# A change to a kernel

A Trainium2 kernel in Tile for eight cores. Each change is traced through the code before it is run; then its result is given, and at the end why.

## The inputs

From the reference program:

~~~python
kernel_name = 'mk_xattn_seq_d1_seqx_r4_8824ba'
~~~

The reference program's inputs, by name, type and shape, before any split over the cores:

~~~text
x: bfloat16 [8, 512, 320]
ctx_2048: bfloat16 [8, 64, 512]
fside_S_0: bfloat16 [512]
L0_xattn_W_q: bfloat16 [320, 320]
L0_xattn_W_k: bfloat16 [512, 320]
L0_xattn_W_v: bfloat16 [512, 320]
L0_xattn_W_k_ip: bfloat16 [512, 320]
L0_xattn_W_v_ip: bfloat16 [512, 320]
L0_xattn_W_out: bfloat16 [320, 320]
L0_xattn_b_out: bfloat16 [320]
~~~

## The kernel

This version passes the check below.

~~~python
import numpy as np
import ml_dtypes
from concourse import mybir
from concourse.libnrt import PhysicalAddress, logical_to_physical_core_id
from concourse.kernels.custom_comms.operand import get_peer_info
ET = mybir.EngineType
AF = mybir.ActivationFunctionType
ALU = mybir.AluOpType
AX = mybir.AxisListType
BF = mybir.dt.bfloat16
F32 = mybir.dt.float32
H, DH, T, NIP = 20, 16, 60, 4
NPAIR = H // 2
C = 320
E = 512
NJ = 4
def input_shard_spec():
    return {
        "x": (("core_a", "core_b", "hbm"), None, None),
        "ctx_2048": (("core_a", "core_b", "hbm"), None, None),
    }
def _consts():
    p = np.arange(128)
    ident = np.eye(128)
    mask8 = (p[:, None] // 16 == np.arange(8)[None, :]).astype(np.float32)
    maskA = ((p[:, None] // 16) % 2 == np.arange(2)[None, :]).astype(np.float32)
    maskV = ((p[:, None] // 64 == np.arange(2)[None, :]) & (p[:, None] % 64 < T)).astype(np.float32)
    maskG = ((p[:, None] // 64 == p[None, :] // 64) & (p[:, None] % 64 < T) & (p[None, :] % 64 < T)).astype(np.float32)
    sel = np.zeros((4, 32, 3, 2, 64), np.float32)
    for g in range(4):
        for c in range(3 if g < 2 else 2):
            for i in range(2):
                sel[g, g * 6 + c * 2 + i, c, i, :T] = 1.0
    a = np.concatenate([ident, mask8, maskA, maskV], 1).astype(ml_dtypes.bfloat16)
    b = np.concatenate([maskG, sel.reshape(128, 384)], 1).astype(ml_dtypes.bfloat16)
    return a, b
def kernel(tc, ins, outs):
    nc = tc.nc
    out = outs[0]
    x, ctx, fs = ins["x"], ins["ctx_2048"], ins["fside_S_0"]
    Wq, Wk, Wv = ins["L0_xattn_W_q"], ins["L0_xattn_W_k"], ins["L0_xattn_W_v"]
    Wki, Wvi, Wo, bo = (ins["L0_xattn_W_k_ip"], ins["L0_xattn_W_v_ip"], ins["L0_xattn_W_out"], ins["L0_xattn_b_out"])
    ca, cs = _consts()
    ca_d = nc.inline_tensor(ca, name="ca_const")
    cs_d = nc.inline_tensor(cs, name="cs_const")
    with (
        tc.sbuf_pool(name="cst", bufs=1) as cp,
        tc.sbuf_pool(name="wk", bufs=4) as wp,
        tc.psum_pool(name="ps", bufs=3) as pp,
        tc.psum_pool(name="pq", bufs=2) as pq,
        tc.psum_pool(name="pu", bufs=2) as pu,
    ):
        def ct(shape, name, dt=BF):
            return cp.tile(shape, dt, name=name)
        def bank(dt=F32, name="bank", t="s"):
            pool = {"a": pp, "s": pq, "u": pu}[t]
            return pool.tile([128, 512 if dt == F32 else 1024], dt, name=name, tag=t)
        xs = [ct([128, 2, 384], f"xs{h}") for h in range(2)]
        cx = ct([64, E], "cx")
        wq = ct([128, 3, 384], "wq")
        wk = ct([128, 4, 384], "wk_")
        wv = ct([128, 4, C], "wv")
        wki = ct([128, 4, 384], "wki")
        wvi = ct([128, 4, 384], "wvi")
        wo = ct([128, 3, C], "wo")
        wf = ct([128, C], "wf")
        cst = ct([128, 140], "cst")
        cst2 = ct([128, 512], "cst2")
        fmb = ct([128, NJ], "fmb")
        fm = ct([128, NJ], "fm", F32)
        ident = cst[:, 0:128]
        mask8 = cst[:, 128:136]
        maskA = cst[:, 136:138]
        maskV = cst[:, 138:140]
        maskG = cst2[:, 0:128]
        sel = cst2[:, 128:512].rearrange("p (c m) -> p c m", c=3)
        with tc.manual_schedule(engines={ET.PE, ET.DVE, ET.Activation, ET.Pool, ET.SP}):
            xv = x[0].rearrange("(p j) c -> p j c", j=NJ)
            nc.sync.dma_start(out=cst[:], in_=ca_d[:, :])
            nc.scalar.dma_start(out=wk[:, :, 0:C], in_=Wk.rearrange("(k p) c -> p k c", p=128))
            nc.sync.dma_start(out=cx[:], in_=ctx[0])
            nc.sync.dma_start(out=xs[0][:, :, 0:C], in_=xv[:, 0:2, :])
            nc.sync.dma_start(out=wq[:, 0:2, 0:C], in_=Wq[0:256, :].rearrange("(k p) c -> p k c", p=128))
            nc.sync.dma_start(out=wq[0:64, 2, 0:C], in_=Wq[256:320, :])
            nc.scalar.dma_start(out=cst2[:], in_=cs_d[:, :])
            nc.sync.dma_start(out=wv[:], in_=Wv.rearrange("(k p) c -> p k c", p=128))
            nc.sync.dma_start(out=xs[1][:, :, 0:C], in_=xv[:, 2:4, :])
            nc.sync.dma_start(out=wki[:, :, 0:C], in_=Wki.rearrange("(k p) c -> p k c", p=128))
            nc.sync.dma_start(out=wvi[:, :, 0:C], in_=Wvi.rearrange("(k p) c -> p k c", p=128))
            nc.sync.dma_start(out=fmb[:], in_=fs.rearrange("(p j) -> p j", j=NJ))
            nc.sync.dma_start(out=wo[:, 0:2, :], in_=Wo[0:256, :].rearrange("(k p) c -> p k c", p=128))
            nc.sync.dma_start(out=wo[0:64, 2, :], in_=Wo[256:320, :])
            nc.scalar.preload_act_table_set("natural_log_exp_and_others")
            warm = ct([128, 512], "warm")
            nc.vector.memset(warm[:], 0.0)
            wb = bank(name="wb")
            for _ in range(8):
                nc.tensor.matmul(wb[:], lhsT=warm[:, 0:128], rhs=warm[:], start=True, stop=True)
            for h in range(2):
                nc.vector.memset(xs[h][:, :, C:384], 0.0)
            nc.vector.memset(wq[:, :, C:384], 0.0)
            nc.vector.memset(wq[64:128, 2, :], 0.0)
            nc.vector.memset(wk[:, :, C:384], 0.0)
            m = ct([128, NJ, 32], "m")
            nc.vector.memset(m[:], 0.0)
            oxt = [ct([128, 384], f"oxt{j}") for j in range(NJ)]
            oxi = [ct([128, 128], f"oxi{j}") for j in range(NJ)]
            nc.gpsimd.memset(wki[:, :, C:384], 0.0)
            nc.gpsimd.memset(wvi[:, :, C:384], 0.0)
            nc.gpsimd.memset(wo[64:128, 2, :], 0.0)
            nc.gpsimd.memset(wf[:], 0.0)
            nc.gpsimd.dma_start(out=wf[80:81, :], in_=bo[None, :])
            ones = ct([128, 128], "ones")
            nc.gpsimd.memset(ones[:], 1.0)
            for j in range(NJ):
                nc.vector.memset(oxt[j][:, C:384], 0.0)
                nc.vector.memset(oxi[j][:, 80:128], 0.0)
                nc.vector.memset(oxi[j][:, 80:81], 1.0)
            kb = ct([128, 3, 2, 64], "kb")
            ctp = bank(BF, "ctp", "u")
            for k in range(4):
                nc.tensor.transpose(ctp[:, k * 64:(k + 1) * 64], cx[:, k * 128:(k + 1) * 128], ident[0:64, 0:64])
            cT = ct([128, 4, 2, 64], "cT")
            ctv = ctp[:, 0:256].rearrange("p (k t) -> p k t", k=4)
            nc.vector.tensor_copy(cT[:, :, 0, :], ctv)
            nc.scalar.copy(cT[:, :, 1, :], ctv)
            xT = [ct([128, 3, 128], f"xT{j}") for j in range(NJ)]
            qT = [ct([128, 3, 128], f"qT{j}") for j in range(NJ)]
            def x_transpose(j, eng):
                tp = bank(BF, "xtp", "u")
                for c in range(3):
                    nc.tensor.transpose(tp[:, c * 128:(c + 1) * 128], xs[j // 2][:, j % 2, c * 128:(c + 1) * 128], ident)
                dst = xT[j][:].rearrange("p c s -> p (c s)")
                if eng == "v":
                    nc.vector.tensor_copy(dst, tp[:, 0:384])
                else:
                    nc.scalar.copy(dst, tp[:, 0:384])
            def q_proj(j):
                qp = bank(name="qp", t="u")
                for c in range(3):
                    for k in range(3):
                        nc.tensor.matmul(qp[:, c * 128:(c + 1) * 128], lhsT=wq[:, k, c * 128:(c + 1) * 128], rhs=xT[j][:, k, :], start=(k == 0), stop=(k == 2))
                nc.scalar.copy(qT[j][:].rearrange("p c s -> p (c s)"), qp[:, 0:384])
            def scores_max(j, pair):
                g0 = 2 * pair
                sx = [bank(name="sx", t="a") for _ in range(2)]
                for c in range(3 if g0 == 0 else 2):
                    for g in (g0, g0 + 1):
                        nc.tensor.matmul(sx[g - g0][:, c * 128:(c + 1) * 128], lhsT=qT[j][32 * g:32 * g + 32, c, :],
                                         rhs=kb[32 * g:32 * g + 32, c], start=True, stop=True, tile_position=(32 * g, 0))
                nh = 6 if g0 == 0 else 4
                for g in (g0, g0 + 1):
                    nc.vector.tensor_reduce(
                        out=m[:, j, g * 6:g * 6 + nh],
                        in_=sx[g - g0][:, 0:nh * 64].rearrange("p (h t) -> p h t", t=64)[:, :, 0:T],
                        axis=AX.X, op=ALU.max, negate=True)
            nb = pu.tile([128, 512], F32, name="nb", tag="nb", bufs=1)
            def n2(j):
                return nb[:, j * H:(j + 1) * H]
            def ipS(j):
                return nb[:, 80 + j * 80:160 + j * 80]
            PT, UU = {}, {}
            MT = {}
            def max_t(j):
                mtp = bank(BF, "mtp")
                for g in range(4):
                    nc.tensor.transpose(mtp[32 * g:32 * g + 32, 0:128], m[:, j, :], ident)
                mT = wp.tile([128, 128], BF, name="mT")
                nc.scalar.copy(mT[:], mtp[:, 0:128])
                MT[j] = mT
                PT[j] = []
            def expo(j, pair):
                g0 = 2 * pair
                mT = MT[j]
                sts = [bank(name="st") for _ in range(2)]
                nc_ = 3 if g0 == 0 else 2
                for c in range(nc_):
                    for s_ in range(2):
                        for g in (g0, g0 + 1):
                            rows = slice(32 * g, 32 * g + 32)
                            dst = sts[g - g0][:, c * 128:(c + 1) * 128]
                            if s_ == 0:
                                nc.tensor.matmul(dst, lhsT=sel[rows, c, :], rhs=mT[rows, :], start=True, stop=False, tile_position=(32 * g, 0))
                            else:
                                nc.tensor.matmul(dst, lhsT=kb[rows, c], rhs=qT[j][rows, c, :], start=False, stop=True, tile_position=(32 * g, 0))
                for g in (g0, g0 + 1):
                    n = nc_ * 128
                    pt = wp.tile([128, 384], BF, name=f"pt{g}")
                    nc.scalar.activation(pt[:, 0:n], sts[g - g0][:, 0:n], AF.Exp, scale=0.25)
                    PT[j].append(pt)
            def values(j, offload):
                u = pu.tile([128, 512], F32, name="u", tag="u", bufs=2)
                UU[j] = u
                for g in range(4):
                    n = 384 if g < 2 else 256
                    pt = PT[j][g]
                    yp = bank(name="yp", t="a")
                    nc.tensor.matmul(yp[:, 0:n], lhsT=g2[:], rhs=pt[:, 0:n], start=True, stop=True)
                    py = wp.tile([128, 384], BF, name=f"py{g}", bufs=3)
                    if offload and g == 3:
                        ys = wp.tile([128, 256], BF, name="ys", bufs=2)
                        nc.scalar.copy(ys[:], yp[:, 0:n])
                        nc.gpsimd.tensor_tensor(out=py[:, 0:n], in0=ys[:], in1=pt[:, 0:n], op=ALU.mult)
                    else:
                        nc.vector.tensor_tensor(out=py[:, 0:n], in0=yp[:, 0:n], in1=pt[:, 0:n], op=ALU.mult)
                    for c in range(3 if g < 2 else 2):
                        pr = 4 * c + g
                        nc.tensor.matmul(u[:, pr * 42:(pr + 1) * 42], lhsT=pt[:, c * 128:(c + 1) * 128], rhs=vb[:, pr], start=True, stop=True)
                    PT[j][g] = (pt, py)
            def norms(j):
                for g in range(4):
                    for c in range(3 if g < 2 else 2):
                        pr = 4 * c + g
                        nc.tensor.matmul(nb[:, j * H + 2 * pr:j * H + 2 * pr + 2], lhsT=PT[j][g][1][:, c * 128:(c + 1) * 128], rhs=maskV, start=True, stop=True)
            def ip_scores(j):
                for c in range(3):
                    nn = 32 if c < 2 else 16
                    nc.tensor.matmul(nb[:, 80 + j * 80 + 32 * c:80 + j * 80 + 32 * c + nn], lhsT=qT[j][:, c, :],
                                     rhs=kip[:, c].rearrange("p h n -> p (h n)")[:, 0:nn], start=True, stop=True)
            kip = ct([128, 3, 8, 4], "kip")
            vip = ct([128, 3, 8, 4], "vip")
            def ip_proj(w, dst, nm):
                ip = bank(name="ip", t="u")
                for c in range(3):
                    for k in range(4):
                        nc.tensor.matmul(ip[:, c * 4:(c + 1) * 4], lhsT=w[:, k, c * 128:(c + 1) * 128], rhs=cT[:, k, 0, T:64], start=(k == 0), stop=(k == 3))
                sm = ct([128, 12], nm)
                nc.scalar.copy(sm[:], ip[:, 0:12])
                nc.gpsimd.tensor_tensor(
                    out=dst[:],
                    in0=sm[:].rearrange("p (c n) -> p c n", c=3).unsqueeze(2).to_broadcast([128, 3, 8, 4]),
                    in1=mask8.unsqueeze(1).unsqueeze(3).to_broadcast([128, 3, 8, 4]),
                    op=ALU.mult)
            os_ = [ct([128, C], f"o{j}") for j in range(NJ)]
            W, F, EE = {}, {}, {}
            def fin_a(j):
                uv = UU[j][:, 0:420].rearrange("p (h e) -> p h e", e=21)
                w0 = wp.tile([128, H], F32, name="w0")
                nc.scalar.activation(w0[:], uv[:, :, 16], AF.Square, scale=1e-12)
                nc.vector.tensor_tensor(out=w0[:], in0=n2(j), in1=w0[:], op=ALU.max)
                w1 = wp.tile([128, H], F32, name="w1")
                nc.scalar.activation(w1[:], w0[:], AF.Ln)
                nc.scalar.activation(w1[:], w1[:], AF.Exp, scale=-0.5)
                W[j] = w1
            def text_out(j, offload):
                uv = UU[j][:, 0:420].rearrange("p (h e) -> p h e", e=21)
                rec = wp.tile([128, H], F32, name="rec")
                nc.vector.reciprocal(rec[:], uv[:, :, 16])
                dst = oxt[j][:, 0:C].rearrange("p (h d) -> p h d", d=DH)
                rb = rec[:].unsqueeze(2).to_broadcast([128, H, DH])
                if offload:
                    us = wp.tile([128, H, DH], F32, name="us", bufs=2)
                    nc.scalar.copy(us[:], uv[:, :, 0:DH])
                    nc.gpsimd.tensor_tensor(out=dst, in0=us[:], in1=rb, op=ALU.mult)
                else:
                    nc.vector.tensor_tensor(out=dst, in0=uv[:, :, 0:DH], in1=rb, op=ALU.mult)
            def fin_b(j):
                uv = UU[j][:, 0:420].rearrange("p (h e) -> p h e", e=21)
                f = wp.tile([128, H, NIP], F32, name="f")
                fv = f[:].rearrange("p h n -> p (h n)")
                nc.vector.tensor_tensor(out=f[:], in0=uv[:, :, 17:21], in1=W[j][:].unsqueeze(2).to_broadcast([128, H, NIP]), op=ALU.mult)
                nc.vector.scalar_tensor_tensor(out=fv, in0=ipS(j), scalar=0.25, in1=fv, op0=ALU.mult, op1=ALU.add)
                mx = wp.tile([128, H], F32, name="mx")
                nc.vector.tensor_reduce(out=mx[:], in_=f[:], axis=AX.X, op=ALU.max)
                nc.vector.tensor_tensor(out=f[:], in0=f[:], in1=mx[:].unsqueeze(2).to_broadcast([128, H, NIP]), op=ALU.subtract)
                e = wp.tile([128, H, NIP], F32, name="e")
                nc.scalar.activation(e[:], f[:], AF.Exp)
                EE[j] = e
            def fin_c(j):
                e = EE[j]
                se = wp.tile([128, H], F32, name="se")
                nc.vector.tensor_reduce(out=se[:], in_=e[:], axis=AX.X, op=ALU.add)
                nc.vector.reciprocal(se[:], se[:])
                nc.vector.scalar_tensor_tensor(
                    out=oxi[j][:, 0:80].rearrange("p (h n) -> p h n", n=NIP), in0=e[:],
                    scalar=fm[:, j:j + 1],
                    in1=se[:].unsqueeze(2).to_broadcast([128, H, NIP]), op0=ALU.mult, op1=ALU.mult)
            OT = {}
            def out_a(j):
                otp = bank(BF, "otp")
                for k in range(3):
                    nc.tensor.transpose(otp[:, k * 128:(k + 1) * 128], oxt[j][:, k * 128:(k + 1) * 128], ident)
                oT = wp.tile([128, 4, 128], BF, name="oT")
                nc.scalar.copy(oT[:, 0:3].rearrange("p k s -> p (k s)"), otp[:, 0:384])
                fp = bank(name="fp", t="a")
                for k in range(3):
                    nc.tensor.matmul(fp[:, 0:C], lhsT=oT[:, k, :], rhs=wo[:, k, :], start=(k == 0), stop=False)
                OT[j] = (oT, fp)
            def out_b(j):
                oT, fp = OT[j]
                otp = bank(BF, "otp2")
                nc.tensor.transpose(otp[:, 0:128], oxi[j][:], ident)
                nc.scalar.copy(oT[:, 3], otp[:, 0:128])
                for c in range(3):
                    w_ = 128 if c < 2 else 64
                    nc.tensor.matmul(fp[:, c * 128:c * 128 + w_], lhsT=xT[j][:, c, :], rhs=ident[:, 0:w_], start=False, stop=False)
                nc.tensor.matmul(fp[:, 0:C], lhsT=oT[:, 3, :], rhs=wf[:], start=False, stop=True)
                nc.scalar.copy(os_[j][:], fp[:, 0:C])
            x_transpose(0, "v")
            kp = bank(name="kp", t="u")
            for c in range(3):
                for k in range(4):
                    nc.tensor.matmul(kp[:, c * 64:(c + 1) * 64], lhsT=wk[:, k, c * 128:(c + 1) * 128], rhs=cT[:, k, 0, :], start=(k == 0), stop=(k == 3))
            nc.vector.tensor_tensor(
                out=kb[:],
                in0=kp[:, 0:192].rearrange("p (c t) -> p c t", c=3).unsqueeze(2).to_broadcast([128, 3, 2, 64]),
                in1=maskA.unsqueeze(1).unsqueeze(3).to_broadcast([128, 3, 2, 64]),
                op=ALU.mult)
            nc.vector.memset(kb[:, :, :, T:64], 0.0)
            q_proj(0)
            x_transpose(1, "v")
            x_transpose(2, "v")
            x_transpose(3, "v")
            scores_max(0, 0)
            q_proj(1)
            scores_max(0, 1)
            q_proj(2)
            scores_max(1, 0)
            max_t(0)
            q_proj(3)
            scores_max(1, 1)
            expo(0, 0)
            gp = bank(name="gp", t="u")
            for k in range(4):
                nc.tensor.matmul(gp[:, 0:128], lhsT=cT[:, k], rhs=cT[:, k], start=(k == 0), stop=(k == 3))
            gs = ct([128, 128], "gs", F32)
            nc.scalar.copy(gs[:], gp[:, 0:128])
            sqc = ct([128, 4, 4], "sqc")
            nc.gpsimd.tensor_tensor(out=sqc[:], in0=cT[:, :, 0, T:64], in1=cT[:, :, 0, T:64], op=ALU.mult)
            g2 = ct([128, 128], "g2")
            nc.gpsimd.tensor_tensor(out=g2[:], in0=gs[:], in1=maskG, op=ALU.mult)
            np_ = bank(name="np_", t="u")
            for k in range(4):
                nc.tensor.matmul(np_[:, 0:4], lhsT=ones[:], rhs=sqc[:, k, :], start=(k == 0), stop=(k == 3))
            rn = ct([128, 4], "rn", F32)
            rn2 = ct([128, 4], "rn2", F32)
            nc.vector.tensor_scalar(rn[:], np_[:, 0:4], 1e-24, 4.0, ALU.max, ALU.mult)
            expo(0, 1)
            nc.scalar.activation(rn[:], rn[:], AF.Ln)
            nc.scalar.activation(rn2[:], rn[:], AF.Exp, scale=-0.5)
            vp = bank(name="vp", t="u")
            for k in range(4):
                nc.tensor.matmul(vp[:, 0:C], lhsT=cT[:, k], rhs=wv[:, k, :], start=(k == 0), stop=(k == 3))
            vs = ct([128, C], "vs")
            nc.scalar.copy(vs[:], vp[:, 0:C])
            vb = ct([128, NPAIR, 2, 21], "vb")
            nc.gpsimd.tensor_tensor(
                out=vb[:, :, :, 0:DH],
                in0=vs[:].rearrange("p (a i d) -> p a i d", a=NPAIR, i=2),
                in1=maskV.unsqueeze(1).unsqueeze(3).to_broadcast([128, NPAIR, 2, DH]),
                op=ALU.mult)
            nc.gpsimd.tensor_copy(vb[:, :, :, 16], maskV.unsqueeze(1).to_broadcast([128, NPAIR, 2]))
            tn = ct([128, 2, 4], "tn", F32)
            rt = ct([128, 4], "rt", F32)
            nc.gpsimd.tensor_tensor(out=rt[:], in0=gs[:, T:64], in1=rn2[:], op=ALU.mult)
            nc.gpsimd.tensor_tensor(
                out=tn[:], in0=rt[:].unsqueeze(1).to_broadcast([128, 2, 4]),
                in1=maskV.unsqueeze(2).to_broadcast([128, 2, 4]), op=ALU.mult)
            nc.gpsimd.tensor_copy(vb[:, :, :, 17:21], tn[:].unsqueeze(1).to_broadcast([128, NPAIR, 2, 4]))
            nc.gpsimd.tensor_copy(fm[:], fmb[:])
            max_t(1)
            scores_max(2, 0)
            expo(1, 0)
            scores_max(2, 1)
            ip_proj(wki, kip, "kips")
            expo(1, 1)
            max_t(2)
            scores_max(3, 0)
            expo(2, 0)
            scores_max(3, 1)
            ip_proj(wvi, vip, "vips")
            expo(2, 1)
            for j in range(NJ):
                ip_scores(j)
            values(0, True)
            max_t(3)
            expo(3, 0)
            wp_ = bank(name="wp_")
            for c in range(3):
                nr = 32 if c < 2 else 16
                nc.tensor.matmul(wp_[32 * c:32 * c + nr, 0:C], lhsT=vip[:, c].rearrange("p h n -> p (h n)")[:, 0:nr], rhs=wo[:, c, :], start=True, stop=True)
            nc.scalar.copy(wf[0:80, :], wp_[0:80, 0:C])
            expo(3, 1)
            values(1, True)
            norms(0)
            fin_a(0)
            text_out(0, True)
            fin_b(0)
            fin_c(0)
            values(2, True)
            norms(1)
            out_a(0)
            out_b(0)
            fin_a(1)
            text_out(1, True)
            fin_b(1)
            fin_c(1)
            values(3, False)
            norms(2)
            out_a(1)
            out_b(1)
            fin_a(2)
            text_out(2, False)
            norms(3)
            fin_a(3)
            fin_b(2)
            text_out(3, False)
            fin_c(2)
            fin_b(3)
            out_a(2)
            out_b(2)
            out_a(3)
            fin_c(3)
            out_b(3)
        rv = [ct([128, 8, C], f"rv{j}") for j in range(NJ)]
        oall = out.rearrange("b (p j) c -> p b j c", j=NJ)
        with tc.collective(replica_groups=[list(range(8))], shared_outs=[r[:] for r in rv], sems=NJ) as cc:
            for arm in tc.SwitchCoreId([ET.Pool, ET.SP], n=128):
                r = arm.logical % 8
                dst = arm.logical - r
                core = lambda q: PhysicalAddress.from_phys(logical_to_physical_core_id(dst + q))
                info = get_peer_info(arm.pa, core(0))
                if r != 0:
                    for j in range(NJ):
                        cc.remote_dma(rv[j][:, r, :], os_[j][:], remote_sem=cc.sems[j],
                                      pid=info.peer_pid, routing_id=info.peer_routing_id,
                                      dma_engine_mask=info.peer_dma_mask)
                else:
                    cc.wait_entry_barrier(synchronizes=[r_[:] for r_ in rv])
                    tot = sum(get_peer_info(core(q), core(0)).peer_dma_mask.bit_count() for q in range(1, 8))
                    for j in range(NJ):
                        nc.sync.dma_start(out=oall[:, 0, j, :], in_=os_[j][:])
                        cc.wait_inc(cc.sems[j], tot, acquire=[rv[j][:]])
                        nc.sync.dma_start(out=oall[:, 1:8, j, :], in_=rv[j][:, 1:8, :])
~~~

## The check

Each version is built for the chip and then run in the instruction-level simulator with its race detector on. The run must end, and the outputs must be finite and agree with the reference within bounds. A version can fail by a data race, a semaphore race, a deadlock, NaN or inf, wrong values, a read of memory that it has not written, or a refusal by the build. The simulator fills memory that was never written with NaN and refuses most reads of bytes that still belong to an earlier tile. Tile gives a tile its slot at its first write; tiles of one tag take their slots in the order in which the code first writes them, while other ready work may be reordered; a deadlock over slots is found when the kernel is built. The race detector takes semaphore waits and drains, with what follows from them, as order. Queue order serves between TensorE's matmuls and transposes, except in the row-tile case below; on another engine it does not order a compute instruction's write after an earlier compute instruction's read, whatever the distance. It also counts as data races, when nothing orders them, two engines on one PSUM bank and 32-partition quadrant, reads included; two matmuls from different row tiles of one tiling mode into one bank and quadrant; and two Pool instructions in which different Q7 cores both read or both write the same 16 partitions, the cores being counted from each operand's start partition. A wait on an engine's compute instruction covers its earlier compute instructions. Most reads of SBUF or PSUM bytes last written under another tensor's name are refused, padding included.

## Change 1, to the kernel above

~~~diff
--- before.py
+++ after.py
@@ -47,8 +47,8 @@
         tc.sbuf_pool(name="cst", bufs=1) as cp,
         tc.sbuf_pool(name="wk", bufs=4) as wp,
         tc.psum_pool(name="ps", bufs=3) as pp,
-        tc.psum_pool(name="pq", bufs=2) as pq,
-        tc.psum_pool(name="pu", bufs=2) as pu,
+        tc.psum_pool(name="pq", bufs=3) as pq,
+        tc.psum_pool(name="pu", bufs=1) as pu,
     ):
         def ct(shape, name, dt=BF):
             return cp.tile(shape, dt, name=name)
@@ -83,8 +83,8 @@
             nc.sync.dma_start(out=wq[:, 0:2, 0:C], in_=Wq[0:256, :].rearrange("(k p) c -> p k c", p=128))
             nc.sync.dma_start(out=wq[0:64, 2, 0:C], in_=Wq[256:320, :])
             nc.scalar.dma_start(out=cst2[:], in_=cs_d[:, :])
+            nc.sync.dma_start(out=xs[1][:, :, 0:C], in_=xv[:, 2:4, :])
             nc.sync.dma_start(out=wv[:], in_=Wv.rearrange("(k p) c -> p k c", p=128))
-            nc.sync.dma_start(out=xs[1][:, :, 0:C], in_=xv[:, 2:4, :])
             nc.sync.dma_start(out=wki[:, :, 0:C], in_=Wki.rearrange("(k p) c -> p k c", p=128))
             nc.sync.dma_start(out=wvi[:, :, 0:C], in_=Wvi.rearrange("(k p) c -> p k c", p=128))
             nc.sync.dma_start(out=fmb[:], in_=fs.rearrange("(p j) -> p j", j=NJ))
@@ -117,7 +117,8 @@
                 nc.vector.memset(oxi[j][:, 80:128], 0.0)
                 nc.vector.memset(oxi[j][:, 80:81], 1.0)
             kb = ct([128, 3, 2, 64], "kb")
-            ctp = bank(BF, "ctp", "u")
+            misc = bank(name="misc", t="u")
+            ctp = misc[:, 352:480].bitcast(BF)
             for k in range(4):
                 nc.tensor.transpose(ctp[:, k * 64:(k + 1) * 64], cx[:, k * 128:(k + 1) * 128], ident[0:64, 0:64])
             cT = ct([128, 4, 2, 64], "cT")
@@ -126,17 +127,16 @@
             nc.scalar.copy(cT[:, :, 1, :], ctv)
             xT = [ct([128, 3, 128], f"xT{j}") for j in range(NJ)]
             qT = [ct([128, 3, 128], f"qT{j}") for j in range(NJ)]
-            def x_transpose(j, eng):
-                tp = bank(BF, "xtp", "u")
-                for c in range(3):
-                    nc.tensor.transpose(tp[:, c * 128:(c + 1) * 128], xs[j // 2][:, j % 2, c * 128:(c + 1) * 128], ident)
-                dst = xT[j][:].rearrange("p c s -> p (c s)")
-                if eng == "v":
-                    nc.vector.tensor_copy(dst, tp[:, 0:384])
-                else:
-                    nc.scalar.copy(dst, tp[:, 0:384])
+            def x_transpose(h):
+                tp = bank(BF, "xtp")
+                for jj in range(2):
+                    for c in range(3):
+                        nc.tensor.transpose(tp[:, jj * 384 + c * 128:jj * 384 + (c + 1) * 128], xs[h][:, jj, c * 128:(c + 1) * 128], ident)
+                return tp
+            def x_evac(tp, j):
+                nc.vector.tensor_copy(xT[j][:].rearrange("p c s -> p (c s)"), tp[:, (j % 2) * 384:(j % 2 + 1) * 384])
             def q_proj(j):
-                qp = bank(name="qp", t="u")
+                qp = bank(name="qp")
                 for c in range(3):
                     for k in range(3):
                         nc.tensor.matmul(qp[:, c * 128:(c + 1) * 128], lhsT=wq[:, k, c * 128:(c + 1) * 128], rhs=xT[j][:, k, :], start=(k == 0), stop=(k == 2))
@@ -154,7 +154,7 @@
                         out=m[:, j, g * 6:g * 6 + nh],
                         in_=sx[g - g0][:, 0:nh * 64].rearrange("p (h t) -> p h t", t=64)[:, :, 0:T],
                         axis=AX.X, op=ALU.max, negate=True)
-            nb = pu.tile([128, 512], F32, name="nb", tag="nb", bufs=1)
+            nb = pu.tile([128, 512], F32, name="nb", tag="nb")
             def n2(j):
                 return nb[:, j * H:(j + 1) * H]
             def ipS(j):
@@ -162,7 +162,7 @@
             PT, UU = {}, {}
             MT = {}
             def max_t(j):
-                mtp = bank(BF, "mtp")
+                mtp = nb[:, 400:464].bitcast(BF)
                 for g in range(4):
                     nc.tensor.transpose(mtp[32 * g:32 * g + 32, 0:128], m[:, j, :], ident)
                 mT = wp.tile([128, 128], BF, name="mT")
@@ -189,7 +189,7 @@
                     nc.scalar.activation(pt[:, 0:n], sts[g - g0][:, 0:n], AF.Exp, scale=0.25)
                     PT[j].append(pt)
             def values(j, offload):
-                u = pu.tile([128, 512], F32, name="u", tag="u", bufs=2)
+                u = pu.tile([128, 512], F32, name="u", tag="u")
                 UU[j] = u
                 for g in range(4):
                     n = 384 if g < 2 else 256
@@ -219,8 +219,8 @@
                                      rhs=kip[:, c].rearrange("p h n -> p (h n)")[:, 0:nn], start=True, stop=True)
             kip = ct([128, 3, 8, 4], "kip")
             vip = ct([128, 3, 8, 4], "vip")
-            def ip_proj(w, dst, nm):
-                ip = bank(name="ip", t="u")
+            def ip_proj(w, dst, nm, off):
+                ip = misc[:, off:off + 12]
                 for c in range(3):
                     for k in range(4):
                         nc.tensor.matmul(ip[:, c * 4:(c + 1) * 4], lhsT=w[:, k, c * 128:(c + 1) * 128], rhs=cT[:, k, 0, T:64], start=(k == 0), stop=(k == 3))
@@ -296,8 +296,9 @@
                     nc.tensor.matmul(fp[:, c * 128:c * 128 + w_], lhsT=xT[j][:, c, :], rhs=ident[:, 0:w_], start=False, stop=False)
                 nc.tensor.matmul(fp[:, 0:C], lhsT=oT[:, 3, :], rhs=wf[:], start=False, stop=True)
                 nc.scalar.copy(os_[j][:], fp[:, 0:C])
-            x_transpose(0, "v")
-            kp = bank(name="kp", t="u")
+            tp0 = x_transpose(0)
+            x_evac(tp0, 0)
+            kp = misc[:, 0:192]
             for c in range(3):
                 for k in range(4):
                     nc.tensor.matmul(kp[:, c * 64:(c + 1) * 64], lhsT=wk[:, k, c * 128:(c + 1) * 128], rhs=cT[:, k, 0, :], start=(k == 0), stop=(k == 3))
@@ -308,19 +309,13 @@
                 op=ALU.mult)
             nc.vector.memset(kb[:, :, :, T:64], 0.0)
             q_proj(0)
-            x_transpose(1, "v")
-            x_transpose(2, "v")
-            x_transpose(3, "v")
+            x_evac(tp0, 1)
+            q_proj(1)
+            tp1 = x_transpose(1)
+            x_evac(tp1, 2)
+            x_evac(tp1, 3)
             scores_max(0, 0)
-            q_proj(1)
-            scores_max(0, 1)
-            q_proj(2)
-            scores_max(1, 0)
-            max_t(0)
-            q_proj(3)
-            scores_max(1, 1)
-            expo(0, 0)
-            gp = bank(name="gp", t="u")
+            gp = misc[:, 192:320]
             for k in range(4):
                 nc.tensor.matmul(gp[:, 0:128], lhsT=cT[:, k], rhs=cT[:, k], start=(k == 0), stop=(k == 3))
             gs = ct([128, 128], "gs", F32)
@@ -329,16 +324,24 @@
             nc.gpsimd.tensor_tensor(out=sqc[:], in0=cT[:, :, 0, T:64], in1=cT[:, :, 0, T:64], op=ALU.mult)
             g2 = ct([128, 128], "g2")
             nc.gpsimd.tensor_tensor(out=g2[:], in0=gs[:], in1=maskG, op=ALU.mult)
-            np_ = bank(name="np_", t="u")
+            q_proj(2)
+            scores_max(0, 1)
+            q_proj(3)
+            scores_max(1, 0)
+            max_t(0)
+            expo(0, 0)
+            scores_max(1, 1)
+            np_ = misc[:, 320:324]
             for k in range(4):
                 nc.tensor.matmul(np_[:, 0:4], lhsT=ones[:], rhs=sqc[:, k, :], start=(k == 0), stop=(k == 3))
             rn = ct([128, 4], "rn", F32)
             rn2 = ct([128, 4], "rn2", F32)
             nc.vector.tensor_scalar(rn[:], np_[:, 0:4], 1e-24, 4.0, ALU.max, ALU.mult)
             expo(0, 1)
+            scores_max(2, 0)
             nc.scalar.activation(rn[:], rn[:], AF.Ln)
             nc.scalar.activation(rn2[:], rn[:], AF.Exp, scale=-0.5)
-            vp = bank(name="vp", t="u")
+            vp = bank(name="vp")
             for k in range(4):
                 nc.tensor.matmul(vp[:, 0:C], lhsT=cT[:, k], rhs=wv[:, k, :], start=(k == 0), stop=(k == 3))
             vs = ct([128, C], "vs")
@@ -359,16 +362,15 @@
             nc.gpsimd.tensor_copy(vb[:, :, :, 17:21], tn[:].unsqueeze(1).to_broadcast([128, NPAIR, 2, 4]))
             nc.gpsimd.tensor_copy(fm[:], fmb[:])
             max_t(1)
-            scores_max(2, 0)
             expo(1, 0)
             scores_max(2, 1)
-            ip_proj(wki, kip, "kips")
+            ip_proj(wki, kip, "kips", 324)
             expo(1, 1)
+            scores_max(3, 0)
             max_t(2)
-            scores_max(3, 0)
             expo(2, 0)
             scores_max(3, 1)
-            ip_proj(wvi, vip, "vips")
+            ip_proj(wvi, vip, "vips", 336)
             expo(2, 1)
             for j in range(NJ):
                 ip_scores(j)
~~~

### Trace

1. The hunks in order.
 - Pools: `pq` goes from 2 to 3 buffers and `pu` from 2 to 1. These are PSUM tags `s`, `u` and `nb`.
 - DMA: the load of `xs[1]` moves ahead of `wv` on the SP queue.
 - `ctp` becomes `misc[:, 352:480].bitcast(BF)`. `misc` is a new tile of tag `u`.
 - `x_transpose(h)` writes two j halves into one `xtp` bank of tag `s`, and `x_evac` copies one half. `qp` moves from tag `u` to tag `s`.
 - `nb` loses `bufs=1` and takes the pool's 1. `mtp` becomes `nb[:, 400:464].bitcast(BF)`.
 - `u` in `values` loses `bufs=2` and takes the pool's 1.
 - `ip_proj` takes an offset into `misc`, 324 or 336.
 - `kp` is `misc[:, 0:192]`, `gp` is `misc[:, 192:320]`, `np_` is `misc[:, 320:324]`, and `vp` moves to tag `s`.
 - The calls up to `expo(2, 1)` are reordered. The text from `values(0, True)` on is unchanged.

2. PSUM space. Tag `a` has 3 banks, `s` has 3, and `u` and `nb` have 1 each, which is 8 in all. The Trainium skill's PSUM page gives 8 banks of 2 KiB per partition, so the count fits exactly. Before, it was 3 + 2 + 2 + 1 = 8.

3. Columns of `misc` (512 fp32). `kp` takes 0–191, `gp` 192–319, `np_` 320–323, the two `ip` 324–335 and 336–347, and `ctp` 352–479. Nothing overlaps. `ctp` holds 128 fp32 words, which is 256 bf16, and the four transposes of 64 columns fill it exactly.

4. Can one `misc` group's `start=True` spoil another's sum? The skill's PSUM page says that such a matmul clears the bits of the whole bank, not the data. Each accumulation here (k = 0..3 for one c) is issued without another `misc` matmul between its members, and TensorE matmuls complete in program order. Finished columns keep their data, so the sums hold. Engines that read `misc` while PE writes other columns touch the same tile, and Tile serializes same-bank pairs within a tensor.

5. `mtp` in `nb`. `ipS(3)` ends at 80 + 3·80 + 80 = 400, and `mtp` takes 400–463, which is 128 bf16. `n2` ends at 80. The groups in `nb` are all single matmuls with `start=True, stop=True`, so bits cleared by a transpose do not matter. `max_t(3)` comes after the four `ip_scores` and leaves columns 80–399 alone.

6. `xtp`: 2·384 = 768 bf16, or 1536 bytes of a 2048-byte bank. `x_evac(tp, j)` reads half j % 2, so `tp0` serves j = 0 and 1 and `tp1` serves 2 and 3. This matches `xs[h][:, jj]`.

7. Tag `s` by hand, 3 slots. `wb` goes to slot 0, `tp0` to slot 1, `qp`(0) to slot 2. `qp`(1) needs a free slot; `wb` has no reader after its eight matmuls, so slot 0 is available. `tp1` then takes the slot freed by `qp`(0) or by `tp0`, whose last read `x_evac(tp0, 1)` is written earlier. A middle trip: `expo(0, 0)` holds two `st`, and both are read by the Exp calls in the same function. `vp`, `wp_`, `otp` and `otp2` are each evacuated by the next copy. No cycle arises on `s`.

8. Reordered reads before writes? `scores_max(2, 0)` needs `qT[2]`, and `q_proj(2)` now stands well before it. `scores_max(1, 0)` needs `qT[1]`, from `q_proj(1)`, which follows `x_evac(tp0, 1)`. `max_t(0)` follows both `scores_max(0, ·)`, and `max_t(2)` follows `scores_max(2, 1)`. `sqc` is written before `np_`, and `gs` before `rt`. All are in order.

9. Tag `u`, now 1 slot. The order of first writes is `misc`, `u`(0), `u`(1), `u`(2), `u`(3). `misc`'s last access is `nc.scalar.copy(sm[:], ip[:, 0:12])` of `ip_proj(wvi, vip, "vips", 336)`, written before `values(0, True)`. `u`(0) therefore gets the slot.

10. `u`(0) to `u`(1). Who still reads `u`(0) when `values(1, True)` wants to write `u`(1)? The unchanged tail reads:
 `values(1, True)` / `norms(0)` / `fin_a(0)` / `text_out(0, True)` / `fin_b(0)`.
 `fin_a(0)` reads `uv[:, :, 16]`, `text_out(0)` reads columns 0–16 of each head, and `fin_b(0)` reads `uv[:, :, 17:21]`. All three use `UU[0]`, and all come after `values(1)`. The slot is released only when those reads are done.

11. Does that close a loop? `values(1)` on PE, for g = 0, issues the `yp` matmul and then `nc.tensor.matmul(u[:, pr * 42:(pr + 1) * 42], ...)`, the first write of `u`(1). It must wait for `fin_b(0)`. `fin_b(0)` multiplies by `W[0]`, which `fin_a(0)` makes from `n2(0)`. `n2(0)` is written by the PE matmuls of `norms(0)`, which follow all of `values(1)` in code order. The chain is: `u`(1) write, `fin_b(0)`, `W[0]`, `norms(0)`, and back to PE behind the `u`(1) write. The loop is closed if PE keeps code order.

12. Could the scheduler lift `norms(0)` above the blocked matmul, since it depends only on `PT[0]`? The block is opened with `tc.manual_schedule(engines={ET.PE, ET.DVE, ET.Activation, ET.Pool, ET.SP})`, which names PE and every engine in the chain. Its definition is not printed; the name and argument say that the written order is kept on these engines. With that order the blocked PE instruction holds `norms(0)` behind it. The earlier version had `bufs=2` here: `u`(0) and `u`(1) lived together, and `u`(2) came only after `fin_b(0)`. The removed argument was what kept the tail free of this cycle.

13. The later trips repeat it. `values(2, True)` stands before `norms(1)` and `fin_b(1)`, and `values(3, False)` before `norms(2)` and `fin_b(2)`. Each would block the same way with one slot.

14. Remaining places. Operands keep legal memories: GpSimd's compute instructions still read only SBUF (`gs`, `sm`, `ys`, `us` and others), and the swapped SP loads write separate tiles. The collective part is untouched.

15. Weighing. The column layouts, the `s` rotation and the moved calls hold. The one fault is the single `u` slot against a tail that keeps two `u` tiles alive. It is a slot cycle, so it would be found when the kernel is built, before any data is computed. The only opening is a scheduler that reorders PE despite the manual schedule. The forecast is a deadlock.

Verdict before the run: it deadlocks (chance of passing: 7 in 100).

### Result

The version deadlocked.

~~~text
concourse.bass_interp.DeadlockException: Deadlock detected!
Tile u_620 (needed by I-625, InstMatmult from kernel.py::208) is waiting for a slot of tag 'u' (without tag= or offset=, a tile's tag is its name) of pool 'pu' (bufs=1); all of that tag's slots are held by u_548.
If the tiles on a line above must be live at the same time, raise bufs= for their tag or give some of them another tag.
Core 0, ins I-626, InstMatmult from kernel.py::208 deadlocked waiting for instruction I-625, InstMatmult from kernel.py::208 to start in instruction I-626
Core 0, ins I-627, InstMatmult from kernel.py::208 deadlocked waiting for instruction I-626, InstMatmult from kernel.py::208 to start in instruction I-627
Core 0, ins I-629, InstMatmult from kernel.py::198 deadlocked waiting for instruction I-627, InstMatmult from kernel.py::208 to start in instruction I-629
Core 0, ins I-631, InstTensorTensor from kernel.py::205 deadlocked waiting for instruction I-629, InstMatmult from kernel.py::198 to complete in instruction I-631
Core 0, ins I-632, InstMatmult from kernel.py::208 deadlocked waiting for instruction I-629, InstMatmult from kernel.py::198 to start in instruction I-632
Core 0, ins I-633, InstMatmult from kernel.py::208 deadlocked waiting for instruction I-626, InstMatmult from kernels/ti
~~~

## Trying a fix

Steps 10 to 12 found this fault. In the message u_620 is `u`(1), first written by I-625 at line 208, and u_548 is `u`(0), holding the only slot of `pu`. The later I-627 and I-629 queue behind that write; the excerpt is cut after that.

~~~diff
--- before.py
+++ after.py
@@ -47,7 +47,7 @@
         tc.sbuf_pool(name="cst", bufs=1) as cp,
         tc.sbuf_pool(name="wk", bufs=4) as wp,
-        tc.psum_pool(name="ps", bufs=3) as pp,
+        tc.psum_pool(name="ps", bufs=2) as pp,
         tc.psum_pool(name="pq", bufs=3) as pq,
-        tc.psum_pool(name="pu", bufs=1) as pu,
+        tc.psum_pool(name="pu", bufs=2) as pu,
     ):
         def ct(shape, name, dt=BF):
@@ -155,5 +155,5 @@
                         in_=sx[g - g0][:, 0:nh * 64].rearrange("p (h t) -> p h t", t=64)[:, :, 0:T],
                         axis=AX.X, op=ALU.max, negate=True)
-            nb = pu.tile([128, 512], F32, name="nb", tag="nb")
+            nb = pu.tile([128, 512], F32, name="nb", tag="nb", bufs=1)
             def n2(j):
                 return nb[:, j * H:(j + 1) * H]
~~~

With two `u` slots, `values(1)` takes the one `misc` has left, and `u`(2) and `u`(3) come after `fin_b(0)` and `fin_b(1)`. Banks are a 2, s 3, u 2, nb 1, again 8. The risk is tag `a` at two: a pair of `sx` fits and is reduced before the next, and `fp` with `yp` never needs three. A fault hidden in the reordered front part or in the new `misc` and `nb` views remains possible but unlikely. Chance of passing: 86 in 100.

The patched version passed the check.

The run confirms that two `u` slots end the deadlock; the patched version was not run on a chip. The patch cures the fault, at the price of tag `a`'s third bank and the change's cut of `u` to one slot. "the only slot of `pu`" is inexact: it is tag `u`'s, since `nb` has its own. The excerpt does not end at I-629 either: it also prints I-631 and I-632, and breaks off in the line of I-633. Writing `values(j+1)` after `fin_b(j)` is another place to mend, but untested.

## Why change 1 failed

The rule: with `bufs=1` on tag `u`, a tile gets the slot only when all readers of the earlier holder are done, and PE kept its written order. The message shows the wait for the slot and its holder; the printed part names neither `norms(0)` nor `fin_b(0)`, so the rest of the loop is read from the code.

In the passing kernel `pu` had two buffers, so the `u` tiles of j = 0 and j = 1 coexisted until `norms(0)` had run and `fin_b(0)` had finished. That protected the order of the tail, which the change left as it was.

On a chip. The build stops while the instructions are being ordered, so no program exists and nothing reaches a chip.

The trace in hindsight. Steps 10 and 11 decided it: late readers of `UU[0]`, then the loop through `norms(0)` back to PE. Their recount holds: three calls read `UU[0]` after `values(1, True)`.

Step 12 is false in "The removed argument was what kept the tail free of this cycle": `bufs=2` there equalled the pool's own 2, so its removal alone changes nothing. The patched version still lacks that argument and passes with `pu` back at 2. Step 12 also rested on a guess, the unprinted meaning of `tc.manual_schedule`; the message bears it out, since the PE instructions of `values(1)` wait in written order behind I-625.

The column ranges in steps 3, 5 and 6 recount correctly (352–479, 400–463, 768 bf16). Step 13's later blocks were not reached by the failing run. In the patched version `u`(2) and `u`(3) are written after `fin_b(0)` and `fin_b(1)`, so two slots suffice.

To carry over. When a pool's buffer count falls to 1, list for each tag that takes it the reads and writes of tile j and check that none of them waits, through its data or through the written order of an engine, for something that stands behind the first write of tile j+1. A reader written later is harmless if nothing it waits for is held up by that write.
